# A change to a kernel

A Trainium2 kernel in raw Bass. Each change is traced through the code before it is run; then its result is given, and at the end why.

## The inputs

From the reference program:

~~~python
kernel_name = 'mk_xattn_ffn_d2_seqx_r4_66c015'
~~~

The reference program's inputs, by name, type and shape:

~~~text
x: float32 [2, 1024, 256]
ctx_768: float32 [2, 77, 192]
mask_BxS_bf1: bool [2, 1024]
mask_BxS2_bf1: bool [2, 77]
L0_xattn_Wq: float32 [256, 256]
L0_xattn_bq: float32 [256]
L0_xattn_Wkv: float32 [512, 192]
L0_xattn_bkv: float32 [512]
L0_xattn_Wo: float32 [256, 256]
L0_xattn_bo: float32 [256]
L0_ffn_Wg: float32 [8, 256]
L0_ffn_W1: float32 [8, 1024, 256]
L0_ffn_b1: float32 [8, 1024]
L0_ffn_Wo: float32 [256, 512]
L0_ffn_bo: float32 [256]
L1_xattn_Wq: float32 [256, 128]
L1_xattn_Wk: float32 [192, 128]
L1_xattn_Wv: float32 [192, 256]
L1_xattn_W_film_in: float32 [256, 512]
L1_xattn_b_film_in: float32 [512]
L1_xattn_W_film_out: float32 [256, 512]
L1_xattn_b_film_out: float32 [512]
L1_xattn_g_norm_in: float32 [256]
L1_xattn_b_norm_in: float32 [256]
L1_xattn_g_norm_out: float32 [256]
L1_xattn_b_norm_out: float32 [256]
L1_xattn_g_ffn: float32 [256]
L1_xattn_b_ffn: float32 [256]
L1_xattn_W1: float32 [256, 1024]
L1_xattn_b1: float32 [1024]
L1_xattn_W2: float32 [1024, 256]
L1_xattn_b2: float32 [256]
L1_xattn_log_dt: float32 [256]
L1_xattn_A_re: float32 [256, 64]
L1_xattn_A_im: float32 [256, 64]
L1_xattn_C_re: float32 [256, 64]
L1_xattn_C_im: float32 [256, 64]
L1_xattn_D_skip: float32 [256]
L1_xattn_mod_gate: float32 []
L1_ffn_w_gate: float32 [256, 8]
L1_ffn_w_expert: float32 [256, 256]
L1_ffn_b_expert: float32 [256]
~~~

## The kernel

This version passes the check below. Parts that the changes do not touch are left out, as marked.

~~~python
import math
from contextlib import ExitStack
import concourse.bass as bass
from concourse import mybir
P = 128
NB, L, D = 2, 1024, 256
NT, TB = NB * L // P, L // P
KD = D // P
BLK = 512
NBLK = NB * L // BLK
S2, DC = 77, 192
CC = DC // 2
# ... lines 13 to 24 left out
BIAS_ROW = 96
NSEL = 2
ST = (NSEL * NB * L + NE * (P - 1)) // P
FLOOR = -0.5 + 1.0 / 512
KCH, KPARTS = 4, 9
KOFF = 2
# ... lines 31 to 36 stand in the diff
BROWS = 2 * 32 + NE
HUGE = 1.0e30
TAKEN = -3.0e38
ROUND = 1.5 * 2.0 ** 23
EPS = 1e-5
# ... lines 42 to 49 left out
class Steps:
    def __init__(self, eng, sem):
        self.eng, self.sem, self.n = eng, sem, 0
    def done(self, ins):
        self.n += 1
        ins.then_inc(self.sem, 1)
    def settle(self):
        self.eng.wait_ge(self.sem, self.n)
def build(nc, d, out, last="F"):
    ctx = ExitStack()
    with ctx:
        def sb(name, shape, dt=F32):
            return ctx.enter_context(nc.sbuf_tensor(name, shape, dt))
        def sem(name):
            return ctx.enter_context(nc.semaphore(name))
        stages = "ABCDEF"[:"ABCDEF".index(last) + 1]
        ps = ctx.enter_context(nc.psum_tensor("ps", [P, 8, BLK], F32))
# ... lines 67 to 85 left out
        rows = sb("rows", [P, 9, D])
        BO0, BOF, GNI, BNI, GNO, BNO, B2, DSKIP, BEXP = range(9)
# ... lines 88 to 93 left out
        arena = sb("arena", [P, ARENA])
        class Region:
            def __init__(self, at=0):
                self.at = at
            def take(self, *dims):
                n = math.prod(dims)
                v = arena[:, self.at:self.at + n]
                self.at += n
                assert self.at <= ARENA, self.at
# ... lines 103 to 115 left out
        assert ra.at <= ARENA - KD * NE * 2 * HID0
# ... lines 117 to 121 left out
        assert rkern.at == rb.at
        KT = rb.take(R, NS)
        zB = Region(2 * NB * GW).take(NT, D)
        assert TB * D <= 2 * NB * GW and (2 * NB * GW + NT * D) <= rkern.at
# ... lines 126 to 136 left out
        assert rb.at <= ARENA - KD * NE * 2 * HID0
# ... lines 138 to 150 left out
        KS0r, KS0i, KSCr, KSCi = (rk.take(4, D) for _ in range(4))
        KS0n, KSCn = rk.take(D), rk.take(D)
# ... lines 153 to 157 left out
        tmpD = kpf[:, 0:2 * 4 * D].rearrange("p (i m n) -> p i m n", i=2, m=4)
# ... lines 159 to 161 left out
        U, XIN = rc.take(NT, D), rc.take(NT, D)
        AT, VW = rc.take(NT * P), rc.take(NB, 2, 2 * D)
# ... lines 164 to 186 left out
        YF0, FI = rd.take(4, 4, D), rd.take(16, P)
        assert rd.at <= keep_kl - (L // P) * D
        XS1 = Region(keep_k + NT * D).take(4, 2, 2, D)
        YF1 = Region(keep_kl + 2048).take(4, 4, D)
        Hs = Region(keep_kl + 2048 + 4096).take(2, BLK)
# ... lines 192 to 221 left out
        s = {n: sem(n) for n in names}
# ... lines 223 to 234 left out
        def ln_stats(v, own, src, n, at, signal, bs=0):
# ... lines 236 to 241 left out
        def ln_rstd(p, own, n, at, stats, count, signal):
            p.wait_ge(s[stats], count)
            own.done(p.tensor_scalar(rstd[:, at:at + n], mv[:, at:at + n, 1], EPS, None, ALU.add))
            own.settle()
            p.tensor_tensor(rstd[:, at:at + n], rstd[:, at:at + n], neghalf[:, 0:n], ALU.pow).then_inc(s[signal], 1)
# ... lines 247 to 254 left out
        def bank(i, n=BLK):
            return ps[:, i, 0:n]
# ... lines 257 to 354 left out
        def _(pe):
            def mm(o, l, r, first, final):
                return pe.matmul(o, l, r, start=first, stop=final)
# ... lines 358 to 438 left out
            if "B" in stages:
# ... lines 440 to 466 left out
                mm(bank(5, NT * NE), ones[:], ohf, True, True).then_inc(s["cntB_ps"], 1)
# ... lines 468 to 518 left out
            if "C" in stages:
                pe.wait_ge(s["wC_in"], 16 * 6)
                for c in range(2):
                    ins = mm(bank(0, NB * S2), wk1[:, c, :], ctxT[:, c, :], c == 0, c == 1)
                ins.then_inc(s["prepC_ps"], 1)
                for g in range(2):
                    for c in range(2):
                        ins = mm(bank(1 + g, NB * S2), wv1[:, c, g * P:(g + 1) * P], ctxT[:, c, :], c == 0, c == 1)
                    ins.then_inc(s["prepC_ps"], 1)
                pe.wait_ge(s["prepC_v"], 2)
                for b in range(NB):
                    for g in range(2):
                        mm(bank(4 + 2 * b + g, SW), wq1[:, g * P:(g + 1) * P], kb1[:, b, :], True, True)\
                            .then_inc(s["prepC_ps"], 1)
                pe.wait_ge(s["prepC_sb"], 7)
                def film_weights():
                    pe.wait_ge(s["wfilm_in"], 32)
                    for b in range(NB):
                        for io in range(2):
                            for g in range(2):
                                ins = mm(ps[0:S2, 2 * b + io, :], vT1[:, g, b * S2:(b + 1) * S2], wfilm[:, g, io, :], g == 0, g == 1)
                            ins.then_inc(s["prepC_ps"], 1)
                for T in range(NT + 1):
# ... lines 542 to 550 left out
                    if T:
# ... lines 552 to 555 left out
                        for f in range(4):
                            ins = mm(ps[:, 6 + n % 2, 0:D], GT[:, n % 2, f, :], wof[:, f, :], f == 0, f == 3)
                        ins.then_inc(s["oB_ps"], 1)
                pe.wait_ge(s["prepC_v"], 6)
                def turn_u(n):
# ... lines 561 to 563 left out
                    for k in range(KD):
                        ins = pe.transpose(ps[:, n % 2, k * P:(k + 1) * P], U[:, n, k * P:(k + 1) * P], ident[:])
                    ins.then_inc(s["uT_ps"], 1)
                def scores(n):
# ... lines 568 to 570 left out
                    mm(bank(2 + n % 2, SW), onerow[:], maskrow[0:1, n // TB, :], True, False)
                    for k in range(KD):
                        ins = mm(bank(2 + n % 2, SW), uT[:, n % 2, k, :], wqk[:, k, n // TB, :], False, k == KD - 1)
# ... lines 574 to 577 left out
                for step in range(NT + 1):
# ... lines 579 to 588 left out
                    if 1 <= step <= 8:
# ... lines 590 to 595 left out
                        for k in range(4):
                            ins = mm(bank(5), DF[:, k, m * P:(m + 1) * P],
# ... lines 598 to 608 left out
                    if step >= 1:
# ... lines 610 to 613 left out
                        mm(bank(6 + n % 2), AT[0:BIAS_ROW + 1, n * P:(n + 1) * P], VW[0:BIAS_ROW + 1, n // TB, 0, :], True, True)\
# ... lines 615 to 618 left out
            if "D" in stages:
                def b1_folded():
                    pe.wait_ge(s["wE_in"], 16 * 3)
                    pe.wait_ge(s["w2_in"], 32)
                    for f in range(HID1 // P):
                        for k in range(KD):
                            ins = mm(ps[:, 5, f:f + 1], w1[:, k, f * P:(f + 1) * P], gb_ffn[:, 1, k:k + 1], k == 0, k == 1)
                    ins.then_inc(s["b1p_ps"], 1)
                def inverse(b):
                    YF = (YF0, YF1)[b]
                    if b:
                        pe.wait_ge(s["unfolded"], 4)
                    else:
                        pe.wait_ge(s["dfx_in"], 32)
                        pe.wait_ge(s["b1p_sb"], 1)
                    for ri in range(2):
                        pe.wait_ge(s["yf_ready"], 2 * b + ri + 1)
                        for q in range(2):
# ... lines 637 to 651 stand in the diff
                for i, (m, ri) in enumerate(S_ORDER):
                    pe.wait_ge(s["sd_ready"], 3 + i // 4)
# ... lines 654 to 669 stand in the diff
                        n = i * 4 + t
                        pe.wait_ge(s["zE_ready"], n + 1)
                        if n >= 2:
                            pe.wait_ge(s["xTE_sb"], n - 1)
                        for k in range(KD):
                            ins = pe.transpose(ps[:, n % 2, k * P:(k + 1) * P], xnE[:, t, k * P:(k + 1) * P], ident[:])
                        ins.then_inc(s["xTE_ps"], 1)
                def expert_F(i, steps=range(5)):
                    for step in steps:
# ... lines 679 to 686 left out
                        if step:
                            n, t = i * 4 + step - 1, step - 1
                            pe.wait_ge(s["zTF_sb"], n + 1)
                            if n:
                                pe.wait_ge(s["yF_sb"], n)
# ... lines 692 to 698 stand in the diff
                    for f in range(HID1 // P):
                        n = i * 8 + f
                        if n >= 2:
                            pe.wait_ge(s["hE_sb"], n - 1)
# ... lines 703 to 713 stand in the diff
                            pe.wait_ge(s["oE_read"], n - 1)
# ... lines 715 to 720 stand in the diff
                pe.wait_ge(s["oh_ready"], 1)
                pe.wait_ge(s["oE_read"], NT)
                ohf = oh.rearrange("p t e -> p (t e)")
                for i, up in enumerate((tri, trir)):
                    mm(bank(4, NT * NE).rearrange("p (t i e) -> p i t e", i=2, e=NE)[:, i], up[:],
                       oh.rearrange("p (t i) e -> p i t e", i=2)[:, i], True, True)
                mm(bank(5, NT * NE), ones[:], ohf, True, True).then_inc(s["cum_ps"], 1)
        @block.scalar
        def _(a):
            own = Steps(a, s["own_a"])
            def copy(o, i):
                return a.activation(o, i, ACT.Copy)
# ... lines 733 to 738 left out
            for b in range(NB):
                for t in range(TB):
                    n = b * TB + t
                    a.wait_ge(s["zTA_ps"], n + 1)
                    copy(zTA[:, :, t * P:(t + 1) * P], ps[:, 6 + n % 2, 0:D].rearrange("p (k c) -> p k c", k=KD))\
# ... lines 744 to 750 left out
                if b == 0:
                    for vb in range(NB):
                        for g in range(2):
                            for c in range(NCH):
                                n, m = (vb * 2 + g) * NCH + c, min(P, GW - c * P)
                                a.wait_ge(s["vwo_ps"], n + 1)
                                copy(vwo[0:m, vb, g * NCH + c, :], ps[0:m, 4 + n % 4, 0:D]).then_inc(s["vwo_sb"], 1)
                NU = 2 * TB
                for step in range(NU + 2):
# ... lines 760 to 764 left out
                    if step >= 2:
# ... lines 766 to 770 left out
                        own.done(copy(PT[:, u % 2, 0:4 * P], bank(4)))
                        copy(PT[0:last_rows, u % 2, 4 * P:5 * P], ps[0:last_rows, 5, 0:P]).then_inc(s["pt_sb"], 1)
            stage_end("scalar", a)
            if "B" in stages:
                a.wait_ge(s["kparam_in"], 16 * 6)
                a.activation(kp[:, 5, :], kp[:, 4, :], ACT.Exp).then_inc(s["kp_exp"], 1)
                for i in range(NBLK + 1):
                    if i < NBLK:
                        for t in range(4):
# ... lines 780 to 783 left out
                            copy(zTB[:, i % 2, :, t * P:(t + 1) * P], ps[:, n % 2, 0:D].rearrange("p (k c) -> p k c", k=KD))\
                                .then_inc(s["zTB_sb"], 1)
                    if i >= 1:
# ... lines 787 to 789 left out
                        copy(sig[0:NE, (i - 1) % 2, :], ps[0:NE, 3, :]).then_inc(s["lgT_sb"], 1)
                a.wait_ge(s["lgB_exp0"], 1)
                a.activation(rt[1], rt[0], ACT.Exp).then_inc(s["lgB_exp"], 1)
                def put_x(u):
# ... lines 794 to 796 left out
                    copy(xTg[:, u % 2, :, :].rearrange("p k c -> p (k c)"), ps[:, 5 + u % 2, 0:D])\
# ... lines 798 to 808 left out
                for st in range(ST + 2):
# ... lines 810 to 820 left out
                    if 1 <= c <= KCH and part < 2:
                        a.wait_ge(s["k_ps"], 2 * (c - 1) + part + 1)
                        rowsk = slice(64 * part, 64 * part + 64)
                        copy(KT[rowsk, :, (c - 1) * 16:c * 16].rearrange("p b c -> p c b"),
# ... lines 825 to 836 left out
            if "C" in stages:
                a.wait_ge(s["prepC_ps"], 1)
                copy(k1T[:, :], bank(0, NB * S2)).then_inc(s["prepC_sb"], 1)
                for g in range(2):
                    a.wait_ge(s["prepC_ps"], 2 + g)
                    copy(vT1[:, g, :], bank(1 + g, NB * S2)).then_inc(s["prepC_sb"], 1)
                for b in range(NB):
                    for g in range(2):
                        a.wait_ge(s["prepC_ps"], 4 + 2 * b + g)
                        copy(wqk[:, g, b, :], bank(4 + 2 * b + g, SW)).then_inc(s["prepC_sb"], 1)
                for T in range(NT):
# ... lines 848 to 850 left out
                    copy(GT[:, T % 2, :, :].rearrange("p f c -> p (f c)"), bank(4 + T % 2)).then_inc(s["sumT_sb"], 1)
                def put_uT(n):
# ... lines 853 to 855 left out
                    copy(uT[:, n % 2, :, :].rearrange("p k c -> p (k c)"), ps[:, n % 2, 0:D]).then_inc(s["uT_sb"], 1)
# ... lines 857 to 860 left out
                def put_spectrum(i):
                    a.wait_ge(s["xf_ps"], i + 1)
                    copy(XS0[:, i // 2, i % 2, :, :].rearrange("p j n -> p (j n)"), bank(5)).then_inc(s["xf_sb"], 1)
# ... lines 864 to 866 left out
                for n in range(NT + 1):
# ... lines 868 to 887 left out
                    if n:
# ... lines 889 to 892 left out
                        copy(AT[0:S2, T * P:(T + 1) * P], ps[0:S2, 4, 0:P]).then_inc(s["AT_sb"], 1)
                        if T < TB:
                            a.wait_ge(s["ks_ps"], T + 1)
                            copy((KS0r, KS0i)[T // 4][:, T % 4, :], ps[:, 5, 0:D]).then_inc(s["ks_sb"], 1)
# ... lines 897 to 901 left out
                        copy(filmS[:, T % 2, :], bank(6 + T % 2)).then_inc(s["film_sb"], 1)
                put_spectrum(7)
                stage_end("scalar", a)
            if "D" in stages:
                a.wait_ge(s["sd_ready"], 4)
# ... lines 907 to 918 stand in the diff
                        a.wait_ge(s["xTE_ps"], i * 4 + t + 1)
                        if t == 0 and i:
                            a.wait_ge(s["hE_ps"], 8 * i)
                        copy(xT[:, :, t * P:(t + 1) * P], ps[:, t % 2, 0:D].rearrange("p (k c) -> p k c", k=KD))\
                            .then_inc(s["xTE_sb"], 1)
                def put_zTF(i, tiles=range(4)):
                    for t in tiles:
# ... lines 926 to 928 left out
                        copy(zTF[:, :, t * P:(t + 1) * P], ps[:, 6, 0:D].rearrange("p (k c) -> p k c", k=KD))\
                            .then_inc(s["zTF_sb"], 1)
                put_xT(0)
                for i in range(NBLK):
                    for f in range(HID1 // P):
                        n = i * 8 + f
# ... lines 935 to 946 stand in the diff
                put_zTF(NBLK - 2)
                put_zTF(NBLK - 1)
                a.wait_ge(s["lgF"], 1)
                a.activation(fs[:, 1], fs[:, 0], ACT.Exp).then_inc(s["lgF_exp"], 1)
        @block.gpsimd
        def _(p):
            own = Steps(p, s["own_p"])
            def add_oE(n):
                p.wait_ge(s["oE_ready"], n + 1)
                p.wait_ge(s["xbE"], n + 1)
                p.tensor_tensor(X[:, n, :], X[:, n, :], oE[:, n % 2, :], ALU.add).then_inc(s["xE_done"], 1)
# ... lines 958 to 964 left out
            def front_A(b):
                ln_rstd(p, own, TB, 0, "lnA_stats", b + 1, "lnA_rstd")
            def bias_A(T):
                p.tensor_tensor(X[:, T, :], X[:, T, :], rows[:, BO0, :], ALU.add).then_inc(s["xbA"], 1)
            front_A(0)
            p.wait_ge(s["rows_in"], 16 * 9)
            for b in range(NB):
                p.wait_ge(s["zA_ready"], (b + 1) * TB)
                for st in range(2 * TB):
                    if b == 0 and st == 8:
                        front_A(1)
                    if b == 1 and st == 8 and "B" in stages:
                        ln_rstd(p, own, TB, 0, "lnB_stats", 1, "lnB_rstd")
# ... lines 978 to 982 left out
                    p.tensor_tensor(pv, pv, smA[:, u % 4, :].unsqueeze(2).broadcast_to([P, HG, S2]), ALU.mult)\
                        .then_inc(s["probs_norm"], 1)
            stage_end("gpsimd", p)
            if "B" in stages:
                ln_rstd(p, own, TB, TB, "lnB_stats", 2, "lnB_rstd")
                for i in range(NSEL * NT // 4):
                    number = iota[:, 4 * i + 1:4 * i + 5].unsqueeze(2).broadcast_to([P, 4, ST])
# ... lines 990 to 996 left out
                p.wait_ge(s["z_out"], 16 * NBLK)
                for st in range(ST + SCAT):
# ... lines 999 to 1009 left out
                    if st >= SCAT and st % 2 == 0 and st < SCAT + 2 * NT:
                        T = (st - SCAT) // 2
                        own.settle()
                        own.done(p.tensor_scalar(bof[:, T % 2, :], rows[:, BOF, :], cw[:, NSEL, T:T + 1], None, ALU.mult))
# ... lines 1014 to 1016 left out
                    if 0 <= c < KCH and part == 5:
# ... lines 1018 to 1020 left out
                        for i, dst in enumerate((Pr, Qr)):
                            p.tensor_tensor(dst.rearrange("p (j c) r -> p j c r", j=2), chan(6, c),
                                            ramps[:, i, :].unsqueeze(1).unsqueeze(1).broadcast_to([P, 2, 16, R]), ALU.mult)\
                                .then_inc(s["kv_arg"], 1)
                stage_end("gpsimd", p)
            if "C" in stages:
                p.memset(AT[:, :], 0.0).then_inc(s["maskC"], 1)
                p.wait_ge(s["maskC"], 1)
                p.memset(AT[BIAS_ROW:BIAS_ROW + 1, :], 1.0).then_inc(s["maskC"], 1)
                p.wait_ge(s["maskC"], 2)
                def rstd_u(b):
                    ln_rstd(p, own, TB, 0, "lnC_stats", b + 1, "lnC_rstd")
# ... lines 1033 to 1044 left out
                p.tensor_tensor(KL[0:1, 0, :], KL[0:1, 0, :], rows[0:1, DSKIP, :], ALU.add).then_inc(s["maskC"], 1)
                for step in range(1, NT + 2):
                    if step == 3:
                        rstd_u(1)
                    if step <= NT:
# ... lines 1050 to 1058 left out
                        p.tensor_tensor(hE, hE, smC[:, n % 2, 2, :].unsqueeze(2).broadcast_to([P, H1, S2]), ALU.mult)\
# ... lines 1060 to 1068 left out
                    if step == TB + 1:
                        p.wait_ge(s["ks_ps"], 8)
                        p.wait_ge(s["xin_ready"], TB)
                        for i, kind in enumerate((ALU.add, ALU.subtract)):
                            p.tensor_tensor(SD[:, i], *folded(0), kind).then_inc(s["sd_ready"], 1)
                    if step <= NT:
                        n = step - 1
                        if n >= 2:
                            p.wait_ge(s["xin_ready"], n - 1)
                        p.wait_ge(s["u_ready"], n + 1)
                        p.tensor_scalar(xn[:, n % 2, :], U[:, n, :], rstd[:, TB + n:TB + n + 1], None, ALU.mult)\
                            .then_inc(s["xn_ready"], 1)
# ... lines 1081 to 1097 stand in the diff
        @block.vector
        def _(v):
            own = Steps(v, s["own_v"])
            def tt(o, x, y, op):
                own.done(v.tensor_tensor(o, x, y, op))
# ... lines 1103 to 1106 left out
            def bc(x, n):
                return x.unsqueeze(2).broadcast_to([x.shape[0], x.shape[1], n])
            def earlier_tiles(a, b, totals):
# ... lines 1110 to 1114 left out
                while shift < NT:
                    own.done(v.tensor_copy(b[:, 0:shift, :], a[:, 0:shift, :]))
                    tt(b[:, shift:NT, :], a[:, shift:NT, :], a[:, 0:NT - shift, :], ALU.add)
# ... lines 1118 to 1142 left out
            def split_bias(i):
# ... lines 1144 to 1150 left out
                if i < 2:
                    tt(rest[part, :], x[part, :], b1r[part, :], ALU.subtract)
# ... lines 1153 to 1161 left out
            for i in range(2):
                for g in range(2):
                    v.wait_ge(s["kv_sb"], 2 * i + g + 1)
                    for b in range(NB):
                        v.tensor_tensor((kblk, vblk)[i][:, g, b, :].rearrange("p (h k) -> p h k", h=HG),
                                        kvT[:, i, g, b * S2:(b + 1) * S2].unsqueeze(1).broadcast_to([P, HG, S2]),
                                        bc(mask16[:], S2), ALU.mult).then_inc(s["kblk_ready"], 1)
            for b in range(NB):
                NU = 2 * TB
                for step in range(NU + 4):
# ... lines 1172 to 1178 left out
                    elif "B" in stages:
                        norm_within(step, lambda j: X[:, j, :], lambda j: zB[:, j, :], "zB_ready",
                                    "lnB_stats", ("lnB_rstd", 1), ("vwo_ps", 4 * NCH))
                    if step < NU:
# ... lines 1183 to 1189 left out
                        v.tensor_tensor(Pb[:, u % 4, :].rearrange("p (c h k) -> p c h k", c=2, h=4), sv,
                                        mxA[:, u % 4, :].rearrange("p (c h) -> p c h", c=2).unsqueeze(3)
                                        .broadcast_to([P, 2, 4, S2]), ALU.subtract).then_inc(s["scores_read"], 1)
# ... lines 1193 to 1204 left out
            if "B" in stages:
                front_B(1)
                v.wait_ge(s["lgB_ps"], NBLK)
                lgp = bank(2, NT * NE).rearrange("p (t e) -> p t e", e=NE)
                desc16 = desc8[:, 0, :].unsqueeze(1).broadcast_to([P, NT, NE])
                def red(o, x, kind):
                    own.done(v.tensor_reduce(o, x, AX, kind))
# ... lines 1212 to 1219 left out
                v.tensor_tensor(rt[0], lgp, bc(r1[0], NE), ALU.subtract).then_inc(s["lgB_exp0"], 1)
# ... lines 1221 to 1301 left out
                v.wait_ge(s["z_out"], 16 * NBLK)
# ... lines 1303 to 1406 left out
            if "C" in stages:
# ... lines 1408 to 1414 left out
                for b in range(NB):
                    v.tensor_tensor(kb1[:, b, :].rearrange("p (h k) -> p h k", h=H1),
                                    k1T[:, b * S2:(b + 1) * S2].unsqueeze(1).broadcast_to([P, H1, S2]),
# ... lines 1418 to 1435 left out
                def norm_u(b, tiles):
                    v.wait_ge(s["k_out"], 64)
                    v.wait_ge(s["lnC_rstd"], b + 1)
                    for t in tiles:
                        normalise(v, U[:, b * TB + t, :], X[:, b * TB + t, :], t).then_inc(s["u_ready"], 1)
                def film_rows():
                    v.wait_ge(s["bfilm_in"], 16 * NB)
                    row = VW[BIAS_ROW:BIAS_ROW + 1, :, :, :]
                    one = row[:, :, :, 0:D]
                    ts(row, row, mgate[BIAS_ROW:BIAS_ROW + 1, 0:1], None, ALU.mult)
                    own.settle()
                    ts(one, one, 1.0, None, ALU.add)
                    for b in range(NB):
                        for io in range(2):
# ... lines 1450 to 1452 left out
                            if io == 0:
                                r97 = slice(0, BIAS_ROW + 1)
                                sc, sh = VW[r97, b, 0, 0:D], VW[r97, b, 0, D:2 * D]
                                tt(xn[r97, 0, :], sc, rows[r97, BNI, :], ALU.mult)
                                own.settle()
                                tt(sh, sh, xn[r97, 0, :], ALU.add)
                                tt(sc, sc, rows[r97, GNI, :], ALU.mult)
# ... lines 1460 to 1482 left out
                for step in range(NT + 1):
# ... lines 1484 to 1492 left out
                    for r in range(TOPK // 8):
                        if n < NT:
                            cur = S if r == 0 else Rr
                            before = own.n
                            for h in range(H1):
                                if r:
                                    v.wait_ge(own.sem, before - H1 + h + 1)
                                own.done(v.max(top[:, par, h, 8 * r:8 * r + 8], hv(cur)[:, h, :]))
                            for h in range(H1):
                                v.wait_ge(own.sem, before + h + 1)
# ... lines 1503 to 1509 left out
                    if 2 <= step <= 9:
                        m = step - 2
                        v.wait_ge(s["ks_sb"], m + 1)
                        v.tensor_tensor((KSCr, KSCi)[m // 4][:, m % 4, :], ps[:, 5, D:2 * D], (KS0r, KS0i)[m // 4][:, m % 4, :],
                                        (ALU.add, ALU.subtract)[m % 4 // 2]).then_inc(s["ks_done"], 1)
                    if n:
                        E = Ex[:, 1 - par, :]
                        own.settle()
                        v.wait_ge(s["weighted"], n)
                        own.done(stt(E, Rk[:, 1 - par, :], TAKEN / 1.5, E, ALU.is_le, ALU.mult))
                        own.settle()
                        v.tensor_reduce(a77[:, 1 - par, :], E.rearrange("p (h k) -> p k h", h=H1), AX, ALU.add)\
                            .then_inc(s["attn_ready"], 1)
                v.wait_ge(s["ks_done"], 8)
                for re, im, ny in ((KS0r, KS0i, KS0n), (KSCr, KSCi, KSCn)):
                    own.done(v.tensor_copy(ny, re[:, 0, :]))
                    own.settle()
                    own.done(v.tensor_copy(ny[0:1, :], im[0:1, 0, :]))
                    own.settle()
# ... lines 1529 to 1544 stand in the diff
                    else:
# ... lines 1546 to 1619 stand in the diff
                    v.tensor_tensor(U[:, n, :], U[:, n, :], ps[:, 4 + n % 2, 0:D], ALU.add).then_inc(s["oE_read"], 1)
                    v.wait_ge(s["oE_read"], n + 1)
                    ln_stats(v, own, lambda j: U[:, n, :], 1, 8 + n % 2, "lnO_stats", bs=TB + n % 2)
                def norm_E(n):
                    v.wait_ge(s["lnO_rstd"], n + 1)
                    if n >= 2:
                        v.wait_ge(s["xE_done"], n - 1)
                    own.done(normalise(v, oE[:, n % 2, :], U[:, n, :], 8 + n % 2))
                    own.settle()
                    v.tensor_tensor(oE[:, n % 2, :], oE[:, n % 2, :], rows[:, GNO, :], ALU.mult).then_inc(s["oE_ready"], 1)
                def stats_F(i):
                    v.wait_ge(s["xE_done"], 4 * i + 4)
                    ln_stats(v, own, lambda j: X[:, 4 * i + j, :], 4, 4, "lnF_stats", bs=4)
                def norm_F(i):
                    v.wait_ge(s["lnF_rstd"], i + 1)
                    if i >= 2:
                        v.wait_ge(s["zTF_ps"], 4 * i - 4)
                    for t in range(4):
                        normalise(v, zF[:, i % 2, t, :], X[:, 4 * i + t, :], 4 + t).then_inc(s["zF_ready"], 1)
                def back_F(i, tiles=range(4)):
                    for t in tiles:
                        n = 4 * i + t
# ... lines 1642 to 1659 stand in the diff
                    back_F(NBLK - 2, (0,))
                norm_E(NT - 1)
            if "F" in stages:
                back_F(NBLK - 2, (1,))
                stats_F(NBLK - 1)
                back_F(NBLK - 2, (2,))
                norm_F(NBLK - 1)
                back_F(NBLK - 2, (3,))
                back_F(NBLK - 1)
# ... lines 1669 to 1671 left out
                v.tensor_tensor(fs[:, 0], lg, bc(r16[:, 0, :], NE), ALU.subtract).then_inc(s["lgF"], 1)
                tt(oh, lg, bc(r16[:, 0, :], NE), ALU.is_equal)
                own.settle()
                tt(oh, oh, desc8[:, 0, :].unsqueeze(1).broadcast_to([P, NT, NE]), ALU.mult)
# ... lines 1676 to 1685 left out
                tt(fs[:, 4], before, bank(4, NT * NE).rearrange("p (t e) -> p t e", e=NE), ALU.add)
# ... lines 1687 to 1691 left out
                tt(r16[:, 5, :], r16[:, 4, :], r16[:, 3, :], ALU.mult)
# ... lines 1693 to 1699 left out
def host_inputs(inp):
# ... lines 1701 to 1719 left out
    def half_step(t, m, ri):
        freq = 4 * p[None, :].astype(np.int64) + FREQ[m]
        a = np.pi * (((2 * t[:, None].astype(np.int64) + 1) * freq) % (2 * N)) / N
        w = (np.cos(a), -np.sin(a))[ri]
        if m == 0 and ri:
# ... lines 1725 to 1727 left out
    o["c_dftx"] = np.concatenate([half_step(ts_[k], m, ri) for ri in range(2) for m in range(4) for k in range(2)], 1)\
# ... lines 1729 to 1731 left out
    o["c_dfti"] = np.concatenate([half_step(ts_[q], m, ri).T * weight[m, ri][:, None]
                                  for q in range(2) for m in range(4) for ri in range(2)], 1).astype(np.float32)
# ... lines 1734 to 1763 left out
def kernel(**inputs):
# ... lines 1765 to 1768 left out
    d = {k: nc.dram_tensor(f"in_{k}", a.shape, mybir.dt.from_np(a.dtype), kind="ExternalInput").ap()
         for k, a in arrays.items()}
    out = nc.dram_tensor("out", (NB, L, D), F32, kind="ExternalOutput").ap()
# ... lines 1772 to 1774 left out
~~~

## The check

Each version is built for the chip and then run in the instruction-level simulator with its race detector on. The run must end, and the outputs must be finite and agree with the reference within bounds. A version can fail by a data race, a semaphore race, a deadlock, NaN or inf, wrong values, a read of memory that it has not written, or a refusal by the build. The simulator fills memory that was never written with NaN and refuses most reads of bytes that still belong to an earlier tile.

## Change 1, to the kernel above

~~~diff
--- before.py
+++ after.py
@@ -31,6 +31,7 @@
 KW = 32
 FREQ = (0, 2, 1, 3)
 XSLOT = (0, 1, 3, 2)
+HG_BANK = ((2, 3, 4, 5), (2, 3, 0, 1))
 S_ORDER = ((0, 0), (1, 0), (2, 1), (3, 1), (0, 1), (1, 1), (2, 0), (3, 0))
 ARENA = 37144
 SCAT = 4
@@ -637,15 +638,15 @@
                             for odd in (1, 0):
                                 for i in range(2):
                                     m = 2 * ((ri + odd) % 2) + i
-                                    ins = mm(bank(2 + 2 * q + (1 - odd)), FI[:, (q * 4 + m) * 2 + ri, :], YF[:, m, ri::2, :],
+                                    ins = mm(bank(HG_BANK[b][2 * q + (1 - odd)]), FI[:, (q * 4 + m) * 2 + ri, :], YF[:, m, ri::2, :],
                                              ri == 0 and i == 0, ri == 1 and i == 1)
                                 if ri:
                                     ins.then_inc(s["inv_ps"], 1)
                 def film_pair(i):
-                    if i >= 2:
-                        pe.wait_ge(s["xt_ready"], i - 1)
+                    if i:
+                        pe.wait_ge(s["xt_ready"], i)
                     for n in (2 * i, 2 * i + 1):
-                        ins = mm(bank((0, 6)[i % 2] + n % 2), AT[0:BIAS_ROW + 1, n * P:(n + 1) * P],
+                        ins = mm(bank(6 + n % 2), AT[0:BIAS_ROW + 1, n * P:(n + 1) * P],
                                  VW[0:BIAS_ROW + 1, n // TB, 1, :], True, True)
                     ins.then_inc(s["fo_ps"], 1)
                 b1_folded()
@@ -654,16 +655,11 @@
                     if i >= 4:
                         pe.wait_ge(s["xf_sb"], 8 + i - 3)
                     spectrum(m, ri, i % 4)
+                film_pair(0)
                 pe.wait_ge(s["xf_sb"], 16)
-                film_pair(0)
+                inverse(0)
                 film_pair(1)
-                inverse(0)
                 film_pair(2)
-                film_pair(3)
-                inverse(1)
-                for i in range(4, NT // 2):
-                    film_pair(i)
-            if "E" in stages:
                 pe.wait_ge(s["b1p_sb"], 2)
                 def turn_E(i):
                     for t in range(4):
@@ -692,7 +688,7 @@
                             for k in range(KD):
                                 ins = mm(ps[:, 7, 0:D + NE], zTF[:, k, t * P:(t + 1) * P], wx[:, k, :], k == 0, k == KD - 1)
                             ins.then_inc(s["yF_ps"], 1)
-                pe.wait_ge(s["xt_ready"], 7)
+                pe.wait_ge(s["unfolded"], 4)
                 turn_E(0)
                 for i in range(NBLK):
                     pe.wait_ge(s["xTE_sb"], 4 * i + 4)
@@ -703,11 +699,17 @@
                         for k in range(KD):
                             ins = mm(bank(2 + n % 2), w1[:, k, f * P:(f + 1) * P], xT[:, k, :], k == 0, k == KD - 1)
                         ins.then_inc(s["hE_ps"], 1)
+                        if i == 0 and f == 3:
+                            film_pair(3)
+                        if i == 0 and f == 7:
+                            film_pair(4)
                         if i >= 2 and 1 <= f <= 5 and "F" in stages:
                             expert_F(i - 2, (f - 1,))
-                    if i + 1 < NBLK:
+                    if i in (0, 2):
                         turn_E(i + 1)
                     pe.wait_ge(s["hE_sb"], 8 * i + 8)
+                    if i == 1:
+                        inverse(1)
                     for t in range(4):
                         n = i * 4 + t
                         if n >= 2:
@@ -715,6 +717,12 @@
                         for f in range(HID1 // P):
                             ins = mm(ps[:, 4 + n % 2, 0:D], hT[:, f, t * P:(t + 1) * P], w2[:, f, :], f == 0, f == 7)
                         ins.then_inc(s["oE_ps"], 1)
+                        if i == 1 and t:
+                            film_pair(4 + t)
+                    if i == 1:
+                        pe.wait_ge(s["unfolded"], 8)
+                        turn_E(2)
+                        pe.wait_ge(s["xt_ready"], NT // 2)
             if "F" in stages:
                 expert_F(NBLK - 2)
                 expert_F(NBLK - 1)
@@ -907,12 +915,13 @@
                 for i, (m, ri) in enumerate(S_ORDER):
                     a.wait_ge(s["xf_ps"], 8 + i + 1)
                     copy(XS1[:, m, ri, :, :].rearrange("p j n -> p (j n)"), bank(i % 4)).then_inc(s["xf_sb"], 1)
-                for b in range(NB):
+                def put_H(b):
                     for q in range(2):
                         a.wait_ge(s["inv_ps"], 4 * b + 2 * q + 1)
                         if b:
                             a.wait_ge(s["unfolded"], 4)
-                        copy(Hs[:, q, :], bank(2 + 2 * q)).then_inc(s["hs_sb"], 1)
+                        copy(Hs[:, q, :], bank(HG_BANK[b][2 * q])).then_inc(s["hs_sb"], 1)
+                put_H(0)
             if "E" in stages:
                 def put_xT(i):
                     for t in range(4):
@@ -935,12 +944,13 @@
                         a.wait_ge(s["hE_ps"], n + 1)
                         if n == 0:
                             a.wait_ge(s["b1p_sb"], 1)
-                            a.wait_ge(s["xt_ready"], NT // 2)
                         if f == 0 and i:
                             a.wait_ge(s["oE_ps"], 4 * i)
                         a.activation(hT[:, f, :], bank(2 + n % 2), ACT.Gelu, bias=b1p[:, f:f + 1]).then_inc(s["hE_sb"], 1)
                         if i >= 2 and 1 <= f <= 4 and "F" in stages:
                             put_zTF(i - 2, (f - 1,))
+                    if i == 1:
+                        put_H(1)
                     if i + 1 < NBLK:
                         put_xT(i + 1)
             if "F" in stages:
@@ -1081,17 +1091,30 @@
                         p.tensor_tensor(X[:, n, :], X[:, n, :], rows[:, BNO, :], ALU.add).then_inc(s["xbE"], 1)
                 stage_end("gpsimd", p)
             if "E" in stages:
-                ln_rstd(p, own, 4, 0, "lnE_stats", 1, "lnE_rstd")
-                for i in range(NBLK):
-                    if i + 1 < NBLK:
-                        ln_rstd(p, own, 4, 0, "lnE_stats", i + 2, "lnE_rstd")
-                    for t in range(4):
-                        n = i * 4 + t
-                        ln_rstd(p, own, 1, 8 + n % 2, "lnO_stats", n + 1, "lnO_rstd")
-                        if n:
-                            add_oE(n - 1)
-                        if t == 1 and i and "F" in stages:
-                            ln_rstd(p, own, 4, 4, "lnF_stats", i, "lnF_rstd")
+                def rstd_E(i):
+                    ln_rstd(p, own, 4, 0, "lnE_stats", i + 1, "lnE_rstd")
+                def rstd_O(n):
+                    ln_rstd(p, own, 1, 8 + n % 2, "lnO_stats", n + 1, "lnO_rstd")
+                def rstd_F(i):
+                    ln_rstd(p, own, 4, 4, "lnF_stats", i + 1, "lnF_rstd")
+                rstd_E(0)
+                rstd_E(1)
+                for n in range(NT):
+                    rstd_O(n)
+                    if n and n not in (4, 8):
+                        add_oE(n - 1)
+                    if n == 3:
+                        add_oE(3)
+                        rstd_F(0)
+                    if n == 5:
+                        rstd_E(2)
+                    if n == 7:
+                        add_oE(7)
+                        rstd_E(3)
+                    if n == 9:
+                        rstd_F(1)
+                    if n == 13:
+                        rstd_F(2)
                 add_oE(NT - 1)
             if "F" in stages:
                 ln_rstd(p, own, 4, 4, "lnF_stats", NBLK, "lnF_rstd")
@@ -1529,16 +1552,18 @@
                     own.done(v.memset(im[0:1, 0, :], 0.0))
                 stage_end("vector", v)
             if "D" in stages:
-                def front_E(i):
+                def stats_E(i):
+                    own.settle()
                     ln_stats(v, own, lambda j: U[:, 4 * i + j, :], 4, 0, "lnE_stats")
+                def norm_in_E(i):
                     v.wait_ge(s["lnE_rstd"], i + 1)
                     if i:
                         v.wait_ge(s["xTE_ps"], 4 * i)
                     for t in range(4):
                         normalise(v, xnE[:, t, :], U[:, 4 * i + t, :], t).then_inc(s["zE_ready"], 1)
-                    for t in range(4):
-                        own.done(v.tensor_tensor(U[:, 4 * i + t, :], U[:, 4 * i + t, :], rows[:, B2, :], ALU.add))
-                    own.settle()
+                    W = U[:, 4 * i:4 * i + 4, :]
+                    v.wait_ge(s["zE_ready"], 4 * i + 4)
+                    tt(W, W, rows[:, B2, :].unsqueeze(1).broadcast_to([P, 4, D]), ALU.add)
                 def product(o, x, k, k_first):
                     if k_first is None:
                         tt(o, x, k, ALU.mult)
@@ -1546,74 +1571,76 @@
                         tt(o[:, 0, :], x[:, 0, :], k_first, ALU.mult)
                         tt(o[:, 1:4, :], x[:, 1:4, :], k[:, 1:4, :], ALU.mult)
                     return own.n
-                def products(b, r):
+                def spectra(b):
                     xs = (XS0, XS1)[b]
-                    x, Y, Z = (lambda i, j: xs[:, :, i, j, :]), (YF0, YF1)[b][:, :, r, :], (YF0, YF1)[b][:, :, 2 + r, :]
-                    ka0, kb0, ka1, kb1_, na, nb = ((KS0r, KS0i, KSCr, KSCi, None, None), (KS0i, KS0r, KSCi, KSCr, KS0n, KSCn))[r]
-                    T0, T1 = tmpD[:, 0], tmpD[:, 1]
-                    kind = (ALU.subtract, ALU.add)[r]
-                    def after(n):
-                        v.wait_ge(own.sem, n)
+                    return lambda i, j: xs[:, :, i, j, :]
+                def after(n):
+                    v.wait_ge(own.sem, n)
+                def first_block(b, r):
+                    x, Y = spectra(b), (YF0, YF1)[b][:, :, r, :]
+                    ka, kb, kfirst = ((KS0r, KS0i, None), (KS0i, KS0r, KS0n))[r]
                     own.settle()
                     if 2 * b + r:
                         v.wait_ge(s["yf_ready"], 2 * b + r)
-                    product(Y, x(0, 0), ka0, None)
-                    first = product(T0, x(1, 0), kb0, na)
-                    product(Z, x(0, 0), ka1, None)
-                    second = product(T1, x(1, 0), kb1_, nb)
-                    after(first)
-                    own.done(v.tensor_tensor(Y, Y, T0, kind))
-                    third = own.n
-                    after(second)
-                    own.done(v.tensor_tensor(Z, Z, T1, kind))
-                    fourth = own.n
-                    after(third)
-                    fifth = product(T0, x(0, 1), ka0, None)
-                    after(fourth)
-                    sixth = product(T1, x(1, 1), kb0, na)
-                    after(fifth)
-                    own.done(v.tensor_tensor(Z, Z, T0, ALU.add))
+                    product(Y, x(0, 0), ka, None)
+                    product(tmpD[:, 0], x(1, 0), kb, kfirst)
+                    own.settle()
+                    tt(Y, Y, tmpD[:, 0], (ALU.subtract, ALU.add)[r])
+                def second_block(b, r):
+                    x, Z = spectra(b), (YF0, YF1)[b][:, :, 2 + r, :]
+                    ka, kb, kfirst = ((KSCr, KSCi, None), (KSCi, KSCr, KSCn))[r]
+                    product(Z, x(0, 0), ka, None)
+                    product(tmpD[:, 1], x(1, 0), kb, kfirst)
+                    own.settle()
+                    tt(Z, Z, tmpD[:, 1], (ALU.subtract, ALU.add)[r])
+                def second_block_end(b, r):
+                    x, Z = spectra(b), (YF0, YF1)[b][:, :, 2 + r, :]
+                    ka, kb, kfirst = ((KS0r, KS0i, None), (KS0i, KS0r, KS0n))[r]
+                    one = product(tmpD[:, 0], x(0, 1), ka, None)
+                    after(own.n - 1)
+                    two = product(tmpD[:, 1], x(1, 1), kb, kfirst)
+                    after(one)
+                    tt(Z, Z, tmpD[:, 0], ALU.add)
                     after(own.n)
-                    v.tensor_tensor(Z, Z, T1, kind).then_inc(s["yf_ready"], 1)
+                    v.tensor_tensor(Z, Z, tmpD[:, 1], (ALU.subtract, ALU.add)[r]).then_inc(s["yf_ready"], 1)
                 def unfold(b):
                     for q in range(2):
                         v.wait_ge(s["inv_ps"], 4 * b + 2 * q + 2)
                         v.wait_ge(s["hs_sb"], 2 * b + q + 1)
-                        g, h = bank(3 + 2 * q).rearrange("p (j n) -> p j n", j=2), Hs[:, q, :].rearrange("p (j n) -> p j n", j=2)
+                        g, h = bank(HG_BANK[b][2 * q + 1]).rearrange("p (j n) -> p j n", j=2), Hs[:, q, :].rearrange("p (j n) -> p j n", j=2)
                         for k, kind in ((q, ALU.add), (3 - q, ALU.subtract)):
                             v.tensor_tensor(Yt[:, k::4, :], g, h, kind).then_inc(s["unfolded"], 1)
                     v.wait_ge(s["unfolded"], 4 * b + 4)
                 def film_add(i):
-                    at = (0, 6)[i % 2]
                     T, W = Yt[:, 2 * i % TB:2 * i % TB + 2, :], U[:, 2 * i:2 * i + 2, :]
                     v.wait_ge(s["fo_ps"], i + 1)
-                    tt(T, T, ps[:, at:at + 2, 0:D], ALU.mult)
-                    own.settle()
-                    v.tensor_tensor(T, T, ps[:, at:at + 2, D:2 * D], ALU.add).then_inc(s["xt_ready"], 1)
+                    tt(T, T, ps[:, 6:8, 0:D], ALU.mult)
+                    own.settle()
+                    v.tensor_tensor(T, T, ps[:, 6:8, D:2 * D], ALU.add).then_inc(s["xt_ready"], 1)
                     v.wait_ge(s["xt_ready"], i + 1)
                     tt(W, W, T, ALU.add)
                 for i, kind in enumerate((ALU.add, ALU.subtract)):
                     v.tensor_tensor(SD[:, i], *folded(1), kind).then_inc(s["sd_ready"], 1)
-                products(0, 0)
+                first_block(0, 0)
+                second_block(0, 0)
+                second_block_end(0, 0)
                 v.wait_ge(s["b1p_ps"], 1)
                 v.tensor_tensor(b1p[:], ps[:, 5, 0:HID1 // P], b1[:], ALU.add).then_inc(s["b1p_sb"], 1)
+                first_block(0, 1)
+                second_block(0, 1)
+                second_block_end(0, 1)
                 ts(w1[:, 0, :], w1[:, 0, :], gb_ffn[:, 0, 0:1], None, ALU.mult)
                 v.tensor_scalar(w1[:, 1, :], w1[:, 1, :], gb_ffn[:, 0, 1:2], None, ALU.mult).then_inc(s["b1p_sb"], 1)
-                products(0, 1)
+                v.wait_ge(s["yf_ready"], 2)
+                unfold(0)
+                film_add(0)
+                film_add(1)
+                stats_E(0)
+                film_add(2)
+                norm_in_E(0)
+                film_add(3)
+                stats_E(1)
                 v.wait_ge(s["xf_sb"], 16)
-                products(1, 0)
-                products(1, 1)
-                v.wait_ge(s["yf_ready"], 4)
-                unfold(0)
-                for i in range(4):
-                    film_add(i)
-                own.settle()
-                unfold(1)
-                for i in range(4, NT // 2):
-                    film_add(i)
-                    if i == 5:
-                        own.settle()
-                        front_E(0)
             if "E" in stages:
                 def add_E(n):
                     v.wait_ge(s["oE_ps"], n + 1)
@@ -1642,18 +1669,49 @@
                         v.wait_ge(s["yF_ps"], n + 1)
                         tt(yF[:, n, :], ps[:, 7, 0:D], rows[:, BEXP, :], ALU.add)
                         v.tensor_copy(lg[:, n, :], ps[:, 7, D:D + NE]).then_inc(s["yF_sb"], 1)
-                own.settle()
-                for i in range(NBLK):
-                    if i + 1 < NBLK:
-                        front_E(i + 1)
-                    if i >= 2 and "F" in stages:
-                        back_F(i - 2)
+                first_block(1, 0)
+                norm_in_E(1)
+                second_block(1, 0)
+                add_E(0)
+                second_block_end(1, 0)
+                add_E(1)
+                norm_E(0)
+                first_block(1, 1)
+                add_E(2)
+                norm_E(1)
+                second_block(1, 1)
+                add_E(3)
+                norm_E(2)
+                second_block_end(1, 1)
+                norm_E(3)
+                v.wait_ge(s["yf_ready"], 4)
+                stats_F(0)
+                norm_F(0)
+                unfold(1)
+                film_add(4)
+                add_E(4)
+                film_add(5)
+                add_E(5)
+                norm_E(4)
+                stats_E(2)
+                film_add(6)
+                add_E(6)
+                norm_E(5)
+                norm_in_E(2)
+                film_add(7)
+                add_E(7)
+                norm_E(6)
+                norm_E(7)
+                stats_E(3)
+                norm_in_E(3)
+                for i in range(2, NBLK):
+                    back_F(i - 2)
                     for t in range(4):
                         n = 4 * i + t
                         add_E(n)
-                        if n:
+                        if n > TB:
                             norm_E(n - 1)
-                        if t == 1 and i and "F" in stages:
+                        if t == 1:
                             stats_F(i - 1)
                             norm_F(i - 1)
                 if "F" in stages:
~~~

### Trace

**1. Hunks in order.**
- `HG_BANK`: batch 0 keeps banks 2 to 5, batch 1 takes 2, 3, 0, 1.
- `inverse`: bank from `HG_BANK`. `film_pair`: always banks 6, 7, and waits `xt_ready >= i`.
- TensorE stage D: `film_pair(0)`, `inverse(0)`, pairs 1, 2; `inverse(1)` and pairs 3 to 7 move into the E loop.
- `xt_ready 7` becomes `unfolded 4` before `turn_E(0)`.
- E loop: pairs 3, 4 at i=0; `inverse(1)`, pairs 5 to 7, `turn_E(2)` at i=1.
- ScalarE: `put_H(b)`, with `put_H(1)` at i=1; the `xt_ready 8` wait before the first Gelu is removed.
- GpSimd: new order of `ln_rstd` and `add_oE`.
- VectorE: `front_E` and `products` split, `film_add` on banks 6:8, new interleaved order.

**2. Can the new order deadlock?**
- - `film_pair(1)` and `(2)` need `film_add(0)` and `(1)`, which follow `unfold(0)`, which needs `inverse(0)` and `put_H(0)`.
- `turn_E(0)` needs `norm_in_E(0)`, after `film_add(2)` (`fo_ps 3`, already issued).
- Pair 3 at f=3 needs `xt_ready 3` from `film_add(2)`. Pair 4 at f=7 needs `film_add(3)`, which needs pair 3.
- `turn_E(1)` needs `norm_in_E(1)`: `lnE_rstd 2` from `rstd_E(1)`, `xTE_ps 4`.
- `inverse(1)` needs `yf_ready 4` from `second_block_end(1, 1)`, after `add_E(3)` (`oE_ps 4`, i=0) and `norm_E(2)` (`xE_done 1`, `add_oE(0)` at n=1).
- `norm_E(3)` needs `xE_done 2`; `stats_F(0)` needs `add_oE(3)`, which needs `norm_E(3)`, earlier.
- i=1: pair 5 needs `film_add(4)` (pair 4 and `unfold(1)`), pair 6 `film_add(5)`, pair 7 `film_add(6)`. Tile n=6 needs `oE_read 5` from `add_E(4)`, which precedes `film_add(5)`.
- `norm_in_E(2)` needs `rstd_E(2)` at n=5, after `add_oE(4)`, which needs `norm_E(4)`, earlier. `norm_in_E(3)` needs `xTE_ps 12` from `turn_E(2)`, and `rstd_E(3)` after `add_oE(7)`, which needs `norm_E(7)`.

Every wait has its producer upstream; no cycle.

**3. PSUM banks.**
- `film_pair(0)` now precedes `xf_sb 16`. It writes banks 6, 7, last read by the `film_sb` copy on ScalarE in stage C, before `stage_end("scalar", a)`, whose body is left out.
- `turn_E(0)` writes banks 0, 1 after `xf_sb 16`. The hE matmuls write 2, 3 and oE 4, 5 after `unfolded 4`, which follows `hs_sb 2`.
- `inverse(1)` writes 2, 3 after `hE_sb 16`, and 0, 1 after `xTE_sb 8`, waited at the top of i=1.
- `turn_E(2)` follows `unfolded 8`, hence `hs_sb 4`.
- `expert_F` and `put_zTF` use banks 6, 7 from i=2, behind `xt_ready 8`. Closed.

**4. `Hs` and `Yt`.** `put_H(1)` waits `unfolded 4`. `unfold(1)` overwrites `Yt`, last read by the own-counted `tt(W, W, T)` of `film_add(3)`; `own.settle()` in `stats_E(1)` covers it.

**5. The removed ScalarE wait.** In the old code `xt_ready 8` kept `hT` writes behind `inverse(1)` and `unfold(1)`. Now `hT`, `xT`, `xnE` and `oE` are written while `XS1`, `YF1`, `Hs`, `FI`, `Yt`, `AT`, `VW`, `KS*` and `tmpD` are still live. The stage E allocation (lines 192 to 221) is left out and unchanged by the diff, so overlap cannot be decided.

**6. `tmpD` and `Y`/`Z` within VectorE.**
- `first_block` settles at entry, waits `yf_ready`, and settles before `tt(Y, Y, tmpD[:, 0])`.
- `second_block` writes `Z` and `tmpD[:, 1]`; the previous read of `tmpD[:, 1]` is the `yf_ready` instruction, waited in `first_block`. Its settle also covers the `Y` update, freeing `tmpD[:, 0]`.
- `second_block_end`: `one` is a single op (`k_first` None), count c+1. `after(own.n - 1)` waits for c, which covers `second_block`'s last op, so `tmpD[:, 1]` may be rewritten. `after(one)` precedes the add. The final `after(own.n)` waits for a count above `two`. The Trainium skill, "PSUM — Partial Sum Buffer", states the VectorE queue is strict FIFO; all increments come from one engine, so the count includes `two`.

The arithmetic matches the old `products`: Z = x00·KSC ∓ x10·KSC' + x01·KS0 ∓ x11·KS0'.

**7. The `B2` add on `U` against `add_E`.** The old `front_E` ended with `own.settle()`. The new `norm_in_E` ends with `tt(W, W, ...B2...)`, counted only on `own`. The Trainium skill, "VectorE: DVE Perf Modes", warns that a same-engine read-after-write is not made safe by the drain. `add_E(n)` shows `v.wait_ge(s["oE_ps"], n + 1)` and then reads and writes `U[:, n, :]`.
- Tiles 0 to 3: `film_add(3)` settles after `norm_in_E(0)`.
- Tiles 4 to 7: `second_block(1, 0)` settles after `norm_in_E(1)`.
- Tiles 8 to 11: `film_add(7)` settles after `norm_in_E(2)`.
- Tiles 12 to 15: after `norm_in_E(3)` comes `back_F(0)` (a `tt` and a copy, no settle in the printed lines), `add_E(8)`, `add_E(9)`, then `norm_E(8)` with `own.settle()`, before `add_E(12)`. Closed.

`film_add`'s `tt(W, W, T)` is read by `stats_E`, which settles first: `stats_E(2)` follows `film_add(5)`, `stats_E(3)` follows `film_add(7)`.

**8. `mv` and `rstd` columns 0 to 3.** `stats_E(1)` rewrites `mv` after `norm_in_E(0)` waited `lnE_rstd 1`. `rstd_E(1)` overwrites `rstd[0:4]` after `lnE_stats 2`; `norm_in_E(0)` waited `zE_ready 4`, so its reads are complete. `stats_E(3)` follows `norm_in_E(2)` likewise.

**9. Columns 4 to 7 (F).** `stats_F(0)`, `norm_F(0)`, then `stats_F(1)` at n=9 (`xE_done 8` from `add_oE(7)`). `rstd_F(1)` overwrites `rstd[4:8]`, read by `norm_F(0)`; VectorE never waits on `zF_ready`, but later VectorE increments were waited on in between. At n=9 VectorE runs `add_E(9)`, `norm_E(8)`, `stats_F(1)`; GpSimd runs `rstd_O(9)`, `add_oE(8)`, `rstd_F(1)`. Consistent. `stats_F(2)` needs `xE_done 12`, given at n=12.

**10. Columns 8, 9 (O).** `add_E(n)` stats write column 8 + n % 2. `add_E(2)` follows `norm_E(0)`, which waited `lnO_rstd 1` and settled. `add_E(4)` follows `norm_E(2)`, `add_E(8)` follows `norm_E(6)`, `add_E(9)` follows `norm_E(7)`. The `n > TB` test skips a second `norm_E(7)`. Counts: `oE_ready` 0 to 15 in order, `add_oE` 16 calls in order.

**11. `bs` scratch.** `stats_E` uses `bs=0`, `stats_F` `bs=4`, O `bs=TB + n % 2`; `ln_stats` is left out. `stats_E` settles on entry.

**12. `w1` scaling.** It still follows `b1p_ps 1`. The `ts` on `w1[:, 0]` precedes the instruction raising `b1p_sb 2`, which TensorE waits before `turn_E(0)`. `film_pair(0)` raising `fo_ps` early meets only VectorE's ordered waits.

**13. Forecast.** The printed lines show no certain fault: every bank handover has a wait and the order has no cycle. The riskiest printed access is `inverse(1)` writing banks 0 to 3 mid-stage E, closed by `pe.wait_ge(s["hE_sb"], 8 * i + 8)`, `xTE_sb 8`, and `unfolded 8` before `turn_E(2)`. The open risk is step 5: stage E buffers now written while stage D buffers are live, with the allocation unprinted; an overlap could show as a data race or as wrong values. On the printed lines the version is expected to pass.

Verdict before the run: it passes the check (chance of passing: 52 in 100).

### Result

The version passed the check. It also gave the right result on a Trainium2 chip.

## Why change 1 passed

A near version failed with a data race:

~~~text
RaceCondition: Single-core race (core 0)
WRITE(arena) without proper synchronization with prior op READ(arena) which is DVE instruction #1221, but this WRITE is only synchronized with DVE instructions through #1219.
[cut]
~~~

From that version to this one:

~~~diff
--- before.py
+++ after.py
@@ -1563,4 +1563,5 @@
                         normalise(v, xnE[:, t, :], U[:, 4 * i + t, :], t).then_inc(s["zE_ready"], 1)
                     W = U[:, 4 * i:4 * i + 4, :]
+                    v.wait_ge(s["zE_ready"], 4 * i + 4)
                     tt(W, W, rows[:, B2, :].unsqueeze(1).broadcast_to([P, 4, D]), ALU.add)
                 def product(o, x, k, k_first):
~~~

The place most easily broken is the new `B2` add in `norm_in_E`. Four `normalise` calls read `U[:, 4 * i + t, :]` and increment only `zE_ready`, so `own.settle()` does not count them. Then `tt(W, W, rows[:, B2, :]...)` overwrites those four tiles. `v.wait_ge(s["zE_ready"], 4 * i + 4)` (4, 8, 12, 16) holds that write until all four reads complete.

The near version lacks this line. The deciding rule comes from the message: a write must be synchronized with an earlier VectorE read of the same bytes. The pair is likely in `norm_in_E(0)`. There the last wait on a VectorE increment is `xt_ready` in `film_add(2)`, which fits #1219. One `tt(W, W, T, ALU.add)` follows, then the first `normalise`, which fits #1221.

The earlier kernel passed with no printed wait at this place. It added `B2` tile by tile, on the same slice that `normalise` read, and no printed line shows what protected it. The Trainium skill, "VectorE: DVE Perf Modes", measures only same-engine read-after-write. The near version on a chip: not run.

The trace in hindsight. The forecast was right. Steps 2 and 3 decided it: there is no wait cycle, and each bank handover has a wait. Step 7 tested the `B2` add only against its later reader `add_E`, not against the `normalise` reads before it. Step 8 cited the `zE_ready` wait only for `rstd`. Step 13 named `inverse(1)` as riskiest, not the access that broke in the near version. Three places rested on left-out lines: step 3 (`stage_end`), step 5 (stage E allocation) and step 11 (`ln_stats`). The result settles them: the detector reported no race, and the chip run gave right values.

To carry over. When a change merges per-tile in-place VectorE updates into one wide write, check the earlier reads of those bytes on the same engine as well as the later ones. Reads that increment a named semaphore instead of the engine's own counter are not counted by `settle()`; they need cover of their own, such as a wait on that semaphore or on the increment of a later compute instruction of the same engine, or an explicit drain.
